# A change to a kernel

A Trainium2 kernel in raw Bass. Each change is traced through the code before it is run; then its result is given, and at the end why.

## The inputs

From the reference program:

~~~python
kernel_name = 'mk_flamingo_gated_d1_seqx_r4_e1a205'
~~~

The reference program's inputs, by name, type and shape:

~~~text
x: float32 [128, 128, 256]
ctx_1024: float32 [128, 128, 256]
g_xattn: float32 [1]
g_ffn: float32 [1]
L0_xattn_wq: float32 [256, 256]
L0_xattn_wk: float32 [256, 256]
L0_xattn_wv: float32 [256, 256]
L0_xattn_wo_w: float32 [256, 256]
L0_xattn_wo_b: float32 [256]
L0_ffn_w_router: float32 [256, 16]
L0_ffn_w_fc: float32 [16, 256, 128]
L0_ffn_w_gate: float32 [16, 256, 128]
L0_ffn_w_proj: float32 [16, 128, 256]
~~~

## The kernel

This version passes the check below. Parts that the changes do not touch are left out, as marked.

~~~python
from contextlib import ExitStack
import numpy as np
import concourse.bass as bass
from concourse import mybir
F32 = mybir.dt.float32
F32R = mybir.dt.float32r
BF16 = mybir.dt.bfloat16
I32 = mybir.dt.int32
ALU = mybir.AluOpType
ACT = mybir.ActivationFunctionType
AX_X = mybir.AxisListType.X
P = 128
SEQS, SEQ, DIM = 128, 128, 256
# ... lines 14 to 16 left out
KC = DIM // P
PAIRS = SEQS // 2
UNITS = 8
EXPERTS, TOPK, HID = 16, 2, 128
CAP = TOPK * SEQ // EXPERTS
SLOTS = EXPERTS * CAP
GROUP = P // CAP
GROUPS = SEQS // GROUP
EPS = 1e-5
FAR = float(2.0 ** 100)
EARLY = SEQS - 4
QB = SEQ // 32
def wait_for(eng, sem, value):
    if isinstance(value, int) and value <= 0:
        return
    eng.wait_ge(sem, value)
class Pair:
# ... lines 34 to 43 left out
    def par(self):
        return self.c % 2
    @property
    def half(self):
        return self.i + self.c // 2
    @property
    def beyond(self):
        return self.i * 2 + self.c - PAIRS if isinstance(self.i, int) else -1
    @property
    def real(self):
        return not isinstance(self.i, int) or 0 <= self.i * 2 + self.c < PAIRS
    def landed(self):
        return (self.half + 1) * 16
def attention_block(nc, ctx, T, D):
    def sb(name, shape, dt=F32):
        return ctx.enter_context(nc.sbuf_tensor(name, shape, dt))
    def pb(name):
# ... lines 61 to 73 stand in the diff
    sin = sb("sin_sb", [P, SEQ])
    band_f = sb("band_f", [P, SEQ])
# ... lines 76 to 82 stand in the diff
    stats2 = sb("stats2", [P, 2, 6])
# ... lines 84 to 90 left out
    rstd2 = sb("rstd2", [P, 2])
# ... lines 92 to 110 stand in the diff
    q_lo = sb("q_lo", [P, 2, KC, 2, 2, SEQ], F32R)
# ... lines 112 to 120 left out
    x1 = sb("x1", [P, 2, 2, DIM])
    xn2 = sb("xn2", [P, 2, 2, DIM])
# ... lines 123 to 129 stand in the diff
    names = ("consts_in wproj_in w_split gate_tanh setup_dve setup_pool tb_done "
             "ln_stats ln_aggr rstd_done off_done ve_done xn_done xb_done "
             "tx_done xt_hi_done xt_lo_done ct_hi_done ct_lo_done qt_done kt_done v_done "
             "q_scaled k_scaled q_rotated k_rotated q_head_done q_rest_done q_hi_done q_lo_done k_hi_done k_lo_done v_ready "
             "scores_done part_done turned_done neg_done shift_done shifted probs_done "
# ... lines 135 to 141 stand in the diff
    xr_in = [sem("xr_in0"), sem("xr_in1")]
    x1_out = [sem("x1_out0"), sem("x1_out1")]
    xn2_out = [sem("xn2_out0"), sem("xn2_out1")]
# ... lines 145 to 157 stand in the diff
        for k, name in enumerate(("wq", "wk", "wv", "wo")):
            sp.dma_start(stage[:, k], D[name].rearrange("(k p) e -> p k e", p=P)).then_inc(M["wproj_in"], 16)
        for dst, name in ((cos, "cos"), (sin, "sin"), (band_f, "band"), (qmask, "qmask"), (ident, "ident"),
                          (own, "own")):
            sp.dma_start(dst[:], D[name]).then_inc(M["consts_in"], 16)
        sp.dma_start(wr[:, :, 0:EXPERTS], D["w_router"].rearrange("(k p) e -> p k e", p=P)).then_inc(M["consts_in"], 16)
# ... lines 164 to 169 stand in the diff
                           D[name][:, k * P:(k + 1) * P].rearrange("e c n -> c e n"))
                          for k in range(KC) for f, name in enumerate(("w_gate", "w_fc"))]
        expert_weights.append((flat[:, KC * half:].rearrange("p (e n) -> p e n", e=EXPERTS),
                               D["w_proj"].rearrange("e h c -> h e c")))
        def step(s):
# ... lines 175 to 180 left out
            if n.real:
                wait_for(sp, M["ct_lo_done"], (n - 1).n)
                sp.dma_start(c_in_sb[:, n.par:n.par + 1].rearrange("p o k b t -> p o (k b t)"),
                             D["ctx_t"][bass.ds(n.n, 1)].rearrange("o p f -> p o f")).then_inc(c_in[n.par], 16)
            n = s
            if n.real:
# ... lines 187 to 199 stand in the diff
                sp.dma_start(D["x1_d"][:, bass.ds(n.n * 2, 2)], x1[:, n.par]).then_inc(x1_out[n.par], 16)
                sp.wait_ge(M["xn2_done"], (n + 1).n)
                sp.dma_start(D["xn2_d"][:, bass.ds(n.n * 2, 2)], xn2[:, n.par]).then_inc(xn2_out[n.par], 16)
        run(sp, step)
        for q in x1_out + xn2_out:
            sp.wait_ge(q, 16 * (PAIRS // 2))
    @block.gpsimd
    def _(pool):
        pool.memset(mhalf[:], -0.5).then_inc(M["setup_pool"], 1)
# ... lines 209 to 214 stand in the diff
            for b in range(2):
                last = pool.tensor_tensor(xb[:, b], xr_sb[:, n.par, b], tb[:], ALU.add)
            last.then_inc(M["xb_done"], 1)
        def scale_of_norm(n):
            pool.wait_ge(M["ln_aggr"], (n + 1).n)
            wait_for(pool, M["xn_done"], n.n)
            pool.sem_inc(M["pool_passed"], 1)
            pool.tensor_scalar(ve[:], mv[:, :, 1], EPS, None, ALU.add).then_inc(M["ve_done"], 1)
            pool.tensor_scalar(nm[:], mv[:, :, 0], -1.0, None, ALU.mult)
            pool.wait_ge(M["ve_done"], (n + 1).n)
            pool.tensor_tensor(rstd[:], ve[:], mhalf[:], ALU.pow).then_inc(M["rstd_done"], 1)
            pool.wait_ge(M["rstd_done"], (n + 1).n)
            pool.tensor_tensor(off[:], nm[:], rstd[:], ALU.mult).then_inc(M["off_done"], 1)
# ... lines 228 to 255 left out
        def scale_of_norm2(n):
            pool.wait_ge(M["ln2_aggr"], (n + 1).n)
            wait_for(pool, M["xn2_done"], n.n)
            pool.sem_inc(M["pool_passed"], 1)
            pool.tensor_scalar(ve2[:], mv2[:, :, 1], EPS, None, ALU.add).then_inc(M["ve2_done"], 1)
            pool.tensor_scalar(nm2[:], mv2[:, :, 0], -1.0, None, ALU.mult)
            pool.wait_ge(M["ve2_done"], (n + 1).n)
# ... lines 263 to 280 stand in the diff
    @block.scalar
    def _(act):
# ... lines 283 to 289 stand in the diff
            wait_for(act, M["pv_done"], (seq(n, b) - 2) * 4 + i + 1)
            act.activation(probs_t[:, b, i].rearrange("p j q -> p (j q)"), ST[i][:], ACT.Exp) \
# ... lines 292 to 300 left out
        def context_head(n):
            wait_for(act, M["v_done"], n.n)
            act.wait_ge(c_in[n.par], n.landed())
            act.activation(ct_hi[:].rearrange("p k b t -> p (k b t)"),
                           c_in_sb[:, n.par].rearrange("p k b t -> p (k b t)"), ACT.Copy).then_inc(M["ct_hi_done"], 1)
# ... lines 306 to 355 left out
        def normed2(n):
            act.wait_ge(M["off2_done"], (n + 1).n)
            wait_for(act, xn2_out[n.par], (n - 2).landed())
            for b in range(2):
# ... lines 360 to 365 stand in the diff
            if (s + 2).real:
# ... lines 367 to 374 stand in the diff
                copy_out_t(s, 0)
            if (s - 2).real:
                copy_normed2_t(s - 2)
            if (s + 1).real:
                key_head(s + 1)
                query_head(s + 1)
                masked_heads(s + 1)
# ... lines 382 to 413 stand in the diff
                dve.wait_ge(M["scores_done"], seq(n, b) * 4 + i + 1)
                dve.tensor_reduce(part_max[:, i, 0], ST[i][:].rearrange("p (c l) -> p c l", l=32), AX_X, ALU.max,
# ... lines 416 to 458 left out
            dve.sem_inc(M["dve_passed"], 1)
# ... lines 460 to 474 left out
        def residual_stats(n):
# ... lines 476 to 481 left out
            dve.sem_inc(M["dve_passed"], 1)
# ... lines 483 to 485 left out
        def keep_logits(n):
            dve.wait_ge(M["lg_done"], (n + 1).n)
# ... lines 488 to 511 stand in the diff
            if (s - 1).real:
# ... lines 513 to 527 stand in the diff
                norm_stats(s + 3)
# ... lines 529 to 534 left out
            if s.real:
# ... lines 536 to 553 stand in the diff
            pe.matmul(out, ll, rh, start=False, stop=False)
            return pe.matmul(out, lh, rl, start=False, stop=last)
        def scores(n, b):
            if b == 0:
                for done in ("q_hi_done", "q_lo_done", "k_hi_done", "k_lo_done"):
                    pe.wait_ge(M[done], (n + 1).n)
# ... lines 560 to 594 left out
        def untranspose(n, b):
            pe.wait_ge(M["ot_copied"], n.n * 2 + b + 1)
            if b == 0:
                wait_for(pe, M["logits_done"], (n - 1).n)
# ... lines 599 to 604 stand in the diff
        def transposes(F, src):
            for k in range(KC):
                for b in range(2):
# ... lines 608 to 624 stand in the diff
            wait_for(pe, M["v_ready"], n.n)
            transposes(F0, xn).then_inc(M["tx_done"], 1)
        def normed2_t(n):
            pe.wait_ge(M["xn2_done"], (n + 1).n)
            pe.wait_ge(M["at_lo_done"], (n + 2).n if (n + 1).real else PAIRS)
# ... lines 630 to 639 left out
            pe.sem_inc(M["pe_passed"], 1)
# ... lines 641 to 663 left out
        def output_projection(n, b):
# ... lines 665 to 669 left out
                    pe.wait_ge(M["k_scaled"], (n + 3).n)
# ... lines 671 to 676 stand in the diff
# ... lines 677 to 716 left out
# ... lines 717 to 840 stand in the diff
# ... lines 841 to 855 left out
    def slot(self, ring):
# ... lines 857 to 859 left out
    def landed(self, ring, each=16):
        return (self.n // ring + 1) * each
def expert_block(nc, ctx, T, D):
    LOAD, HEAD, PICK, DISPATCH, GATE, HIDDEN, OUTPUT, FETCH, COLLECT = -14, -11, -10, -9, 0, 2, 3, 13, 15
    FIRST, LAST = LOAD, SEQS + COLLECT
    def sb(name, shape, dt=F32):
        return ctx.enter_context(nc.sbuf_tensor(name, shape, dt))
    def sem(name):
        return ctx.enter_context(nc.semaphore(name))
    def pb(name):
        return ctx.enter_context(nc.psum_tensor(name, [P, 512], F32))
    tiles = T["scaled"][:].rearrange("p b e -> p (b e)").rearrange("p (n c) -> p n c", c=DIM)
    x_in_sb, xr = tiles[:, 0:4], tiles[:, 4:8]
# ... lines 873 to 880 left out
# ... lines 881 to 893 stand in the diff
    x1_in = [sem(f"x1_in{r}") for r in range(4)]
    eo_out = [sem(f"eo_out{r}") for r in range(3)]
    y_out = [sem(f"y_out{r}") for r in range(4)]
# ... lines 897 to 900 left out
    block = ctx.enter_context(nc.Block())
# ... lines 902 to 920 left out
    def _(sp):
        def step(unit, on):
            n = unit(LOAD)
            if on(LOAD):
                wait_for(sp, M["x_hi_done"], n.n - 3)
                wait_for(sp, M["x_lo_done"], n.n - 3)
                sp.dma_start(x_in_sb[:, n.turn(4):n.turn(4) + 1], D["xn2_d"][:, bass.ds(n.n, 1)]) \
                    .then_inc(x_in[n.turn(4)], 16)
            n = unit(FETCH)
            if on(FETCH):
                wait_for(sp, y_out[n.turn(4)], (n - 4).landed(4))
                sp.dma_start(xr[:, n.turn(4):n.turn(4) + 1], D["x1_d"][:, bass.ds(n.n, 1)]) \
                    .then_inc(x1_in[n.turn(4)], 16)
            n = unit(COLLECT)
            if on(COLLECT):
                sp.wait_ge(M["out_done"], n.n + 1)
                sp.dma_start(D["out"][bass.ds(n.n, 1)].rearrange("b t c -> t b c"),
                             xr[:, n.turn(4):n.turn(4) + 1]).then_inc(y_out[n.turn(4)], 16)
        run_flat(sp, step)
        for r, q in enumerate(y_out):
            sp.wait_ge(q, 16 * len(range(r, SEQS, 4)))
    @block.gpsimd
    def _(pool):
# ... lines 944 to 949 stand in the diff
                for k, dst in ((0, first), (1, second)):
                    pool.indirect_dma_start(
                        out=dst[:, n.turn(3)], out_offset=None,
                        in_=D["eo_d"][n.group].rearrange("r e c -> (r e) c"),
                        in_offset=bass.IndirectOffsetOnAxis(ap=collect_row[:, k, n.n:n.n + 1], axis=0)) \
                        .then_inc(rows_in[n.turn(3)], 16)
        run_flat(pool, step)
    @block.scalar
    def _(act):
        def step(unit, on):
# ... lines 960 to 987 left out
            if on(DISPATCH):
                act.wait_ge(M["ds_done"], n.n + 1)
                wait_for(act, M["gu_done"], (n.group - 1) * GROUP)
                act.activation(tokens(s_hi, n), DS[n.slot(2)][:].rearrange("p (k e s) -> p (k e) s", k=KC, s=CAP),
                               ACT.Copy).then_inc(M["s_hi_done"], 1)
# ... lines 993 to 999 stand in the diff
                wait_for(dve, M["eo_done"], n.n - 1)
                dve.tensor_tensor(flat(h_lo[:, n.slot(2)]), HT[n.slot(2)][:, 0:2 * P],
                                  flat(h_hi[:, n.slot(2)]).bitcast(F32), ALU.subtract).then_inc(M["h_lo_done"], 1)
# ... lines 1003 to 1017 left out
                dve.tensor_tensor(gate[:, n.slot(2)], gate[:, n.slot(2)], gu[:, :, 1], ALU.mult).then_inc(M["hid_done"], 1)
# ... lines 1019 to 1038 left out
    def _(pe):
        def split_matmul(out, lhs, rhs, first=True, last=True):
# ... lines 1041 to 1044 left out
        def step(unit, on):
            n = unit(OUTPUT)
            if on(OUTPUT):
# ... lines 1048 to 1050 left out
                for e in range(2):
                    at = n.j * (2 * DIM) + e * DIM
# ... lines 1053 to 1064 left out
            if on(GATE):
# ... lines 1066 to 1068 left out
                for e in range(2):
                    at = n.j * (4 * HID) + e * 2 * HID
# ... lines 1071 to 1077 left out
            if on(DISPATCH):
# ... lines 1079 to 1082 left out
                slot = n.slot(4)
# ... lines 1084 to 1090 left out
def flamingo_kernel(nc, D):
    with ExitStack() as outer:
        def sb(name, shape, dt=F32):
            return outer.enter_context(nc.sbuf_tensor(name, shape, dt))
        D["x1_d"] = nc.dram_tensor("x1_d", [P, SEQS, DIM], F32).ap()
        D["xn2_d"] = nc.dram_tensor("xn2_d", [P, SEQS, DIM], F32).ap()
        D["eo_d"] = [nc.dram_tensor(f"eo_d{g}", [P, EXPERTS, DIM], F32).ap() for g in range(GROUPS)]
        T = {"gates": sb("gates", [P, 4]), "logits": sb("logits", [P, SEQS, EXPERTS])}
# ... lines 1099 to 1119 stand in the diff
    import concourse.bacc as bacc
    from concourse.bass_utils import run_bass_kernel_spmd
    a = {k: np.ascontiguousarray(v) for k, v in inputs.items()}
# ... lines 1123 to 1128 left out
    at = np.arange(P)
# ... lines 1130 to 1146 left out
    D = {n: nc.dram_tensor(n, v.shape, F32, kind="ExternalInput").ap() for n, v in arrays.items()}
    D["out"] = nc.dram_tensor("out", [SEQS, SEQ, DIM], F32, kind="ExternalOutput").ap()
# ... lines 1149 to 1151 left out
~~~

## The check

Each version is built for the chip and then run in the instruction-level simulator with its race detector on. The run must end, and the outputs must be finite and agree with the reference within bounds. A version can fail by a data race, a semaphore race, a deadlock, NaN or inf, wrong values, a read of memory that it has not written, or a refusal by the build. The simulator fills memory that was never written with NaN and refuses most reads of bytes that still belong to an earlier tile. The race detector takes semaphore waits and drains, with what follows from them, as order. Queue order serves between TensorE's matmuls and transposes, except in the row-tile case below; on another engine it does not order a compute instruction's write after an earlier compute instruction's read, whatever the distance. It also counts as data races, when nothing orders them, two engines on one PSUM bank and 32-partition quadrant, reads included; two matmuls from different row tiles of one tiling mode into one bank and quadrant; and two Pool instructions in which different Q7 cores both read or both write the same 16 partitions, the cores being counted from each operand's start partition. A wait on an engine's compute instruction covers its earlier compute instructions. Most reads of SBUF or PSUM bytes last written under another tensor's name are refused, padding included.

## Change 1, to the kernel above

~~~diff
--- before.py
+++ after.py
@@ -61,13 +61,33 @@
         return ctx.enter_context(nc.psum_tensor(name, [P, 512], F32))
     def sem(name):
         return ctx.enter_context(nc.semaphore(name))
-    x_in_sb = sb("x_in_sb", [P, 2, 2, DIM])
-    c_in_sb = sb("c_in_sb", [P, 2, KC, 2, SEQ])
+    used = [0]
+    def shared(name, shape, dt=F32):
+        at = T["arena"] + 4 * used[0]
+        used[0] += int(np.prod(shape[1:]))
+        return nc.alloc_sbuf_tensor_at(name, shape, dt, offset=at)
+    x_in_sb = shared("x_in_sb", [P, 2, 2, DIM])
+    c_in_sb = shared("c_in_sb", [P, 2, KC, 2, SEQ])
+    w_hi = shared("w_hi", [P, 3, KC, DIM], F32R)
+    w_lo = shared("w_lo", [P, 3, KC, DIM], F32R)
+    xn = shared("xn", [P, 2, DIM])
+    xt_hi = shared("xt_hi", [P, KC, 2, SEQ], F32R)
+    xt_lo = shared("xt_lo", [P, KC, 2, SEQ], F32R)
+    ct_hi = shared("ct_hi", [P, KC, 2, SEQ], F32R)
+    ct_lo = shared("ct_lo", [P, KC, 2, SEQ], F32R)
+    q_cos = shared("q_cos", [P, KC, 2 * SEQ])
+    q_sin = shared("q_sin", [P, KC, 2 * SEQ])
+    k_cos = shared("k_cos", [P, KC, 2 * SEQ])
+    k_sin = shared("k_sin", [P, KC, 2 * SEQ])
+    q_rot = shared("q_rot", [P, KC, 2 * SEQ])
+    q_head = shared("q_head", [P, KC, 2 * SEQ], F32R)
+    q_rest = shared("q_rest", [P, KC, 2 * SEQ])
+    k_rot = shared("k_rot", [P, KC, 2 * SEQ])
     xr_sb = sb("xr_sb", [P, 2, 2, DIM])
     xb = sb("xb", [P, 2, DIM])
     stage = T["w_in"][:, 0:4 * KC * DIM].rearrange("p (a k e) -> p a k e", a=4, k=KC)
-    w_hi = sb("w_hi", [P, 4, KC, DIM], F32R)
-    w_lo = sb("w_lo", [P, 4, KC, DIM], F32R)
+    wo_hi = sb("wo_hi", [P, KC, DIM], F32R)
+    wo_lo = sb("wo_lo", [P, KC, DIM], F32R)
     wr = sb("wr", [P, KC, 32])
     tb = sb("tb", [P, DIM])
     cos = sb("cos_sb", [P, SEQ])
@@ -76,7 +96,7 @@
     band = sb("band_sb", [P, 4, SEQ], BF16)
     qmask = sb("qmask_sb", [P, 2])
     own = sb("own_sb", [P, 4 * QB])
-    ident = sb("ident_sb", [P, P])
+    ident = T["ident"]
     ident_b = sb("ident_b", [P, P], BF16)
     ones = sb("ones_r", [P, P], F32R)
     stats = sb("stats", [P, 2, 6])
@@ -92,19 +112,6 @@
     off2 = sb("off2", [P, 2])
     nm2 = sb("nm2", [P, 2])
     mhalf = sb("mhalf", [P, 2])
-    xn = sb("xn", [P, 2, DIM])
-    xt_hi = sb("xt_hi", [P, KC, 2, SEQ], F32R)
-    xt_lo = sb("xt_lo", [P, KC, 2, SEQ], F32R)
-    ct_hi = sb("ct_hi", [P, KC, 2, SEQ], F32R)
-    ct_lo = sb("ct_lo", [P, KC, 2, SEQ], F32R)
-    q_cos = sb("q_cos", [P, KC, 2 * SEQ])
-    q_sin = sb("q_sin", [P, KC, 2 * SEQ])
-    k_cos = sb("k_cos", [P, KC, 2 * SEQ])
-    k_sin = sb("k_sin", [P, KC, 2 * SEQ])
-    q_rot = sb("q_rot", [P, KC, 2 * SEQ])
-    q_head = sb("q_head", [P, KC, 2 * SEQ], F32R)
-    q_rest = sb("q_rest", [P, KC, 2 * SEQ])
-    k_rot = sb("k_rot", [P, KC, 2 * SEQ])
     k_hi = sb("k_hi", [P, 2, KC, 2, SEQ], F32R)
     k_lo = sb("k_lo", [P, 2, KC, 2, SEQ], F32R)
     q_hi = sb("q_hi", [P, 2, KC, 2, 2, SEQ], F32R)
@@ -123,7 +130,21 @@
     x2t = sb("x2t", [P, KC, 2, SEQ])
     lt_sb = sb("lt_sb", [64, SEQ])
     gates = T["gates"]
-    logits = T["logits"]
+    logits, scaled, prob, total, code, rank = (T[k] for k in ("logits", "scaled", "prob", "total", "code", "rank"))
+    rev = T["rev"]
+    before_f = sb("before_f", [P, P])
+    before = sb("before_b", [P, P], BF16)
+    ones_b = sb("ones_b", [P, P], BF16)
+    peak = sb("peak", [P, 4])
+    same_as = sb("same_as", [P, TOPK, 4, EXPERTS])
+    coded = sb("coded", [P, TOPK, 4, EXPERTS])
+    mark = sb("mark", [P, 4, EXPERTS], BF16)
+    rest = sb("rest", [P, 4, EXPERTS])
+    marks = sb("marks", [P, TOPK, 4, EXPERTS], BF16)
+    ranked = sb("ranked", [P, TOPK, 4, EXPERTS])
+    CH = T["chunks"]
+    raw = T["w_in"][:].rearrange("p (c n) -> p c n", c=CH)
+    heads, rests = (T[k][:].rearrange("p (c n) -> p c n", c=CH) for k in ("we_hi", "we_lo"))
     ST = [pb(f"ST{i}") for i in range(4)]
     PO = pb("PO")
     F0, F1, F2 = pb("F0"), pb("F1"), pb("F2")
@@ -135,7 +156,10 @@
              "pv_done ot_copied o2_done rden_done att_done "
              "at_done at_hi_done at_lo_done wo_done x1_done ln2_stats ln2_aggr ve2_done rstd2_done off2_done xn2_done "
              "x2t_done x2t_copied rt_done lt_copied lg_done logits_done "
-             "dve_passed pe_passed pool_passed soft_step soft_exp").split()
+             "dve_passed pe_passed pool_passed "
+             "peak_done less_done exp_done total_done first_done same1_done code1_done expert1_done mark1_done "
+             "rest_done second_done same2_done code2_done expert2_done marks_done ranks_done ranked_done rank_done "
+             "place_done heads_done rests_done w_landed").split()
     M = {n: sem(n) for n in names}
     x_in = [sem("x_in0"), sem("x_in1")]
     c_in = [sem("c_in0"), sem("c_in1")]
@@ -145,13 +169,21 @@
     def seq(n, b):
         return n.n * 2 + b
     def run(eng, step):
-        for c in range(-4, 2):
+        for c in range(-4, 12):
             step(Pair(0, c))
-        with eng.Fori(1, PAIRS // 2 - 2) as i:
+        with eng.Fori(6, PAIRS // 2 - 2) as i:
             step(Pair(i, 0))
             step(Pair(i, 1))
-        for c in range(PAIRS - 4, PAIRS + 2):
+        for c in range(PAIRS - 4, PAIRS + 9):
             step(Pair(0, c))
+    def quad(s, lag):
+        n = s - lag
+        return n if n.par == 1 and n.real else None
+    def four(a, n):
+        return a[:, bass.ds((n - 1).n * 2, 4)]
+    def each(a):
+        return a.rearrange("p (b o) -> p b o", o=1).broadcast_to([P, 4, EXPERTS])
+    every = rev[:].rearrange("p (o e) -> p o e", o=1).broadcast_to([P, 4, EXPERTS])
     block = ctx.enter_context(nc.Block())
     @block.sync
     def _(sp):
@@ -164,6 +196,8 @@
         sp.dma_start(tb[:], D["wo_b"].partition_broadcast(P)).then_inc(M["consts_in"], 16)
         sp.dma_start(gates[:, 0:1], D["g_xattn"].partition_broadcast(P)).then_inc(M["consts_in"], 16)
         sp.dma_start(gates[:, 1:2], D["g_ffn"].partition_broadcast(P)).then_inc(M["consts_in"], 16)
+        for dst, name in ((rev, "rev"), (before_f, "before"), (T["iota"], "iota_c"), (T["seq_row"], "seq_row")):
+            sp.dma_start(dst[:], D[name]).then_inc(T["tables_in"], 16)
         half = EXPERTS * 2 * HID
         flat = T["w_in"][:]
         expert_weights = [(flat[:, k * half:(k + 1) * half].rearrange("p (e f n) -> p e f n", e=EXPERTS, f=2)[:, :, f],
@@ -187,13 +221,10 @@
                 wait_for(sp, M["xb_done"], (n - 1).n)
                 sp.dma_start(xr_sb[:, n.par], D["x"][bass.ds(n.n * 2, 2)].rearrange("b t c -> t b c")) \
                     .then_inc(xr_in[n.par], 16)
-            if s.beyond == -4:
-                sp.dma_start(T["rev"][:], D["rev"]).then_inc(T["tables_in"], 16)
-                sp.dma_start(T["before_f"][:], D["before"]).then_inc(T["tables_in"], 16)
-            if isinstance(s.i, int) and 0 <= s.c - (PAIRS - 4) < len(expert_weights):
-                dst, src = expert_weights[s.c - (PAIRS - 4)]
-                sp.wait_ge(M["w_split"], 2)
-                sp.dma_start(dst, src).then_inc(T["w_landed"], 16)
+            if isinstance(s.i, int) and 4 <= s.c < 4 + len(expert_weights):
+                dst, src = expert_weights[s.c - 4]
+                sp.wait_ge(M["w_split"], 4)
+                sp.dma_start(dst, src).then_inc(M["w_landed"], 16)
             n = s - 2
             if n.real:
                 sp.wait_ge(M["x1_done"], (n + 1).n)
@@ -209,6 +240,7 @@
         pool.memset(v_aug[:, :, :, :, DK:32], 1.0).then_inc(M["setup_pool"], 1)
         pool.wait_ge(M["setup_pool"], 2)
         pool.wait_ge(M["tb_done"], 1)
+        pool.wait_ge(T["tables_in"], 64)
         def residual(n):
             pool.wait_ge(xr_in[n.par], n.landed())
             wait_for(pool, M["x1_done"], n.n)
@@ -263,18 +295,39 @@
             pool.tensor_tensor(rstd2[:], ve2[:], mhalf[:], ALU.pow).then_inc(M["rstd2_done"], 1)
             pool.wait_ge(M["rstd2_done"], (n + 1).n)
             pool.tensor_tensor(off2[:], nm2[:], rstd2[:], ALU.mult).then_inc(M["off2_done"], 1)
+        def less_peak(n):
+            pool.wait_ge(M["peak_done"], n.half + 1)
+            pool.tensor_tensor(four(scaled, n), four(logits, n), each(peak[:]), ALU.subtract).then_inc(M["less_done"], 1)
+        def code_of(n, k):
+            same, done, read = (("same1_done", "code1_done", "expert1_done"), ("same2_done", "code2_done", "expert2_done"))[k]
+            pool.wait_ge(M[same], n.half + 1)
+            wait_for(pool, M[read], n.half)
+            pool.tensor_tensor(coded[:, k], same_as[:, k], every, ALU.mult).then_inc(M[done], 1)
+        def place_of(n):
+            pool.wait_ge(M["ranked_done"], n.half + 1)
+            pool.tensor_tensor(four(logits, n), ranked[:, 0], ranked[:, 1], ALU.add).then_inc(M["place_done"], 1)
+        def route(s):
+            if quad(s, 4):
+                less_peak(quad(s, 4))
+            if quad(s, 5):
+                code_of(quad(s, 5), 0)
+            if quad(s, 7):
+                code_of(quad(s, 7), 1)
+            if quad(s, 9):
+                place_of(quad(s, 9))
         def step(s):
             if (s - 2).real:
                 scale_of_norm2(s - 2)
-            if (s + 2).real:
-                scale_of_norm(s + 2)
             if (s - 1).real:
                 residual(s - 1)
+            route(s)
             if (s + 1).real:
                 rotate(s + 1, "k")
                 rotate(s + 1, "q")
                 query_rest(s + 1)
                 key_rest(s + 1)
+            if (s + 3).real:
+                scale_of_norm(s + 3)
             if (s + 2).real:
                 context_rest(s + 2)
         run(pool, step)
@@ -283,7 +336,9 @@
         act.wait_ge(M["consts_in"], 16 * 10)
         act.activation(gates[:, 2:4], gates[:, 0:2], ACT.Tanh).then_inc(M["gate_tanh"], 1)
         act.wait_ge(M["wproj_in"], 64)
-        act.activation(w_hi[:].rearrange("p a k e -> p (a k e)"), stage.rearrange("p a k e -> p (a k e)"), ACT.Copy) \
+        act.activation(w_hi[:].rearrange("p a k e -> p (a k e)"), stage[:, 0:3].rearrange("p a k e -> p (a k e)"), ACT.Copy) \
+            .then_inc(M["w_split"], 1)
+        act.activation(wo_hi[:].rearrange("p k e -> p (k e)"), stage[:, 3].rearrange("p k e -> p (k e)"), ACT.Copy) \
             .then_inc(M["w_split"], 1)
         def exp_unit(n, b, i):
             act.wait_ge(M["shifted"], seq(n, b) * 4 + i + 1)
@@ -360,6 +415,17 @@
                 last = act.activation(xn2[:, n.par, b], x1[:, n.par, b], ACT.Identity,
                                       bias=off2[:, b:b + 1], scale=rstd2[:, b:b + 1])
             last.then_inc(M["xn2_done"], 1)
+        def exp_logits(n):
+            act.wait_ge(M["less_done"], n.half + 1)
+            act.activation(four(scaled, n), four(scaled, n), ACT.Exp).then_inc(M["exp_done"], 1)
+        def weight_heads(first, end):
+            if first == 0:
+                act.wait_ge(M["w_landed"], 16 * (2 * KC + 1))
+                act.wait_ge(M["v_done"], PAIRS)
+                act.wait_ge(M["k_lo_done"], PAIRS)
+                act.wait_ge(M["ct_lo_done"], PAIRS)
+            for c in range(first, end):
+                act.activation(heads[:, c], raw[:, c], ACT.Copy).then_inc(M["heads_done"], 1)
         def step(s):
             if (s - 1).real:
                 copy_out_t(s - 1, 1)
@@ -367,8 +433,14 @@
                 normed(s + 2)
             if (s - 2).real:
                 normed2(s - 2)
+            if quad(s, 4):
+                exp_logits(quad(s, 4))
+            if s.beyond == -1:
+                weight_heads(0, 3)
             if (s - 1).real:
                 attention_head(s - 1)
+            if s.beyond == 0:
+                weight_heads(8, 10)
             if s.real:
                 for i in range(4):
                     exp_unit(s, 0, i)
@@ -382,32 +454,38 @@
                 copy_values(s + 1)
             if (s - 2).real:
                 copy_logits_t(s - 2)
+            if s.beyond == -1:
+                weight_heads(3, 8)
+            if s.beyond == 0:
+                weight_heads(10, CH)
             if (s + 1).real:
                 masked_rests(s + 1)
+            if (s + 2).real:
+                context_head(s + 2)
             if s.real:
                 for i in range(4):
                     exp_unit(s, 1, i)
             if (s + 2).real:
-                context_head(s + 2)
                 input_head(s + 2)
-            if s.beyond == 0:
-                early = T["scaled"][:, 0:EARLY].rearrange("p b e -> p (b e)")
-                act.wait_ge(M["soft_step"], 2)
-                act.activation(early, early, ACT.Exp).then_inc(M["soft_exp"], 1)
         run(act, step)
     @block.vector
     def _(dve):
         dve.memset(wr[:, :, EXPERTS:32], 0.0).then_inc(M["setup_dve"], 1)
         dve.memset(ones[:].bitcast(F32), 1.0).then_inc(M["setup_dve"], 1)
         dve.memset(part_max[:, :, 1], 0.0).then_inc(M["setup_dve"], 1)
+        dve.memset(ones_b[:], 1.0).then_inc(M["setup_dve"], 1)
         dve.wait_ge(M["gate_tanh"], 1)
         dve.tensor_scalar(tb[:], tb[:], gates[:, 2:3], None, ALU.mult).then_inc(M["tb_done"], 1)
         dve.tensor_copy(ident_b[:], ident[:]).then_inc(M["setup_dve"], 1)
+        dve.wait_ge(T["tables_in"], 64)
+        dve.tensor_copy(before[:], before_f[:]).then_inc(M["setup_dve"], 1)
         for j in range(4):
             dve.tensor_copy(band[:, j], band_f[:]).then_inc(M["setup_dve"], 1)
-        dve.wait_ge(M["w_split"], 1)
-        dve.tensor_tensor(w_lo[:].rearrange("p a k e -> p (a k e)"), stage.rearrange("p a k e -> p (a k e)"),
+        dve.wait_ge(M["w_split"], 2)
+        dve.tensor_tensor(w_lo[:].rearrange("p a k e -> p (a k e)"), stage[:, 0:3].rearrange("p a k e -> p (a k e)"),
                           w_hi[:].rearrange("p a k e -> p (a k e)").bitcast(F32), ALU.subtract).then_inc(M["w_split"], 1)
+        dve.tensor_tensor(wo_lo[:].rearrange("p k e -> p (k e)"), stage[:, 3].rearrange("p k e -> p (k e)"),
+                          wo_hi[:].rearrange("p k e -> p (k e)").bitcast(F32), ALU.subtract).then_inc(M["w_split"], 1)
         def partial_max(n, b):
             wait_for(dve, M["turned_done"], seq(n, b))
             for i in range(4):
@@ -488,24 +566,78 @@
             dve.tensor_copy(logits[:, bass.ds(n.n * 2, 2), :],
                             F2[:, 256:320].rearrange("p (b e) -> p b e", e=32)[:, :, 0:EXPERTS]) \
                 .then_inc(M["logits_done"], 1)
-        def early_softmax(part):
-            row, early, early_logits = T["row"][:, :, 0:EARLY], T["scaled"][:, 0:EARLY], logits[:, 0:EARLY]
-            def per_seq(a):
-                return a.rearrange("p (b o) -> p b o", o=1).broadcast_to([P, EARLY, EXPERTS])
-            if part == 0:
-                dve.wait_ge(M["logits_done"], EARLY // 2)
-                dve.tensor_reduce(row[:, 0], early_logits, AX_X, ALU.max).then_inc(M["soft_step"], 1)
-            if part == 1:
-                dve.wait_ge(M["soft_step"], 1)
-                dve.tensor_tensor(early, early_logits, per_seq(row[:, 0]), ALU.subtract).then_inc(M["soft_step"], 1)
-            if part == 2:
-                dve.wait_ge(M["soft_exp"], 1)
-                dve.tensor_reduce(row[:, 1], early, AX_X, ALU.add).then_inc(M["soft_step"], 1)
-                dve.wait_ge(M["soft_step"], 3)
-                dve.reciprocal(row[:, 2], row[:, 1]).then_inc(M["soft_step"], 1)
-            if part == 3:
-                dve.wait_ge(M["soft_step"], 4)
-                dve.tensor_tensor(early, early, per_seq(row[:, 2]), ALU.mult).then_inc(M["soft_step"], 1)
+        def find_peak(n):
+            dve.wait_ge(M["logits_done"], (n + 1).n)
+            wait_for(dve, M["less_done"], n.half)
+            dve.tensor_reduce(peak[:], four(logits, n), AX_X, ALU.max).then_inc(M["peak_done"], 1)
+        def find_first(n):
+            dve.wait_ge(M["exp_done"], n.half + 1)
+            dve.tensor_reduce(four(total, n), four(scaled, n), AX_X, ALU.add).then_inc(M["total_done"], 1)
+            dve.tensor_reduce(four(prob[:, 0], n), four(scaled, n), AX_X, ALU.max).then_inc(M["first_done"], 1)
+        def expert_of(n, k):
+            dve.wait_ge(M[("code1_done", "code2_done")[k]], n.half + 1)
+            dve.tensor_reduce(four(code[:, k], n), coded[:, k], AX_X, ALU.max) \
+                .then_inc(M[("expert1_done", "expert2_done")[k]], 1)
+        def compare(n, k):
+            wait_for(dve, M[("code1_done", "code2_done")[k]], n.half)
+            dve.wait_ge(M[("first_done", "second_done")[k]], n.half + 1)
+            dve.tensor_tensor(same_as[:, k], rest[:] if k else four(scaled, n), each(four(prob[:, k], n)), ALU.is_equal)                 .then_inc(M[("same1_done", "same2_done")[k]], 1)
+        def drop_first(n):
+            dve.wait_ge(M["expert1_done"], n.half + 1)
+            wait_for(dve, M["rest_done"], n.half)
+            dve.tensor_tensor(mark[:], every, each(four(code[:, 0], n)), ALU.is_equal).then_inc(M["mark1_done"], 1)
+            dve.wait_ge(M["mark1_done"], n.half + 1)
+            wait_for(dve, M["same2_done"], n.half)
+            wait_for(dve, M["second_done"], n.half)
+            dve.scalar_tensor_tensor(out=rest[:], in0=mark[:], scalar=-4.0, in1=four(scaled, n),
+                                     op0=ALU.mult, op1=ALU.add).then_inc(M["rest_done"], 1)
+        def find_second(n):
+            dve.wait_ge(M["rest_done"], n.half + 1)
+            dve.tensor_reduce(four(prob[:, 1], n), rest[:], AX_X, ALU.max).then_inc(M["second_done"], 1)
+        def mark_both(n):
+            dve.wait_ge(M["expert2_done"], n.half + 1)
+            wait_for(dve, M["ranks_done"], n.half)
+            wait_for(dve, M["ranked_done"], n.half)
+            dve.tensor_tensor(marks[:], rev[:].rearrange("p (k b e) -> p k b e", k=1, b=1)
+                              .broadcast_to([P, TOPK, 4, EXPERTS]),
+                              code[:, :, bass.ds((n - 1).n * 2, 4)].rearrange("p k (b o) -> p k b o", o=1)
+                              .broadcast_to([P, TOPK, 4, EXPERTS]), ALU.is_equal).then_inc(M["marks_done"], 1)
+        def ranks_of(n):
+            dve.wait_ge(M["ranks_done"], n.half + 1)
+            wait_for(dve, M["rank_done"], n.half)
+            wait_for(dve, M["place_done"], n.half)
+            dve.scalar_tensor_tensor(out=ranked[:].rearrange("p k b e -> p (k b e)"), in0=F2[:, 0:TOPK * 4 * EXPERTS],
+                                     scalar=1.0, in1=marks[:].rearrange("p k b e -> p (k b e)"),
+                                     op0=ALU.add, op1=ALU.mult).then_inc(M["ranked_done"], 1)
+        def rank_of(n):
+            dve.wait_ge(M["ranked_done"], n.half + 1)
+            dve.tensor_reduce(rank[:, :, bass.ds((n - 1).n * 2, 4)], ranked[:], AX_X, ALU.add).then_inc(M["rank_done"], 1)
+        def route(s):
+            if quad(s, 3):
+                find_peak(quad(s, 3))
+            if quad(s, 4):
+                find_first(quad(s, 4))
+            if quad(s, 5):
+                expert_of(quad(s, 5), 0)
+            if quad(s, 6):
+                find_second(quad(s, 6))
+            if quad(s, 7):
+                expert_of(quad(s, 7), 1)
+            if quad(s, 9):
+                rank_of(quad(s, 9))
+        def route_marks(s):
+            if quad(s, 5):
+                compare(quad(s, 5), 0)
+            if quad(s, 6):
+                drop_first(quad(s, 6))
+            if quad(s, 7):
+                compare(quad(s, 7), 1)
+            if quad(s, 8):
+                mark_both(quad(s, 8))
+        def weight_rests(first, end):
+            for c in range(first, end):
+                dve.wait_ge(M["heads_done"], c + 1)
+                dve.tensor_tensor(rests[:, c], raw[:, c], heads[:, c].bitcast(F32), ALU.subtract).then_inc(M["rests_done"], 1)
         def step(s):
             if s.real:
                 partial_max(s, 0)
@@ -513,15 +645,18 @@
                 normalise(s - 1, 1)
             if s.real:
                 shift_of(s, 0)
-            if s.beyond == 0:
-                early_softmax(0)
-                early_softmax(1)
+            route_marks(s)
+            if s.beyond == -1:
+                weight_rests(0, 3)
             if (s + 1).real:
                 scale(s + 1, "k")
             if (s - 1).real:
                 attention_rest(s - 1)
             if (s + 1).real:
                 scale(s + 1, "q")
+            if s.beyond == 0:
+                weight_rests(7, 8)
+            route(s)
             if s.real:
                 partial_max(s, 1)
             if (s + 3).real:
@@ -536,18 +671,20 @@
                 normalise(s, 0)
             if (s - 1).real:
                 residual_stats(s - 1)
+            if quad(s, 8):
+                ranks_of(quad(s, 8))
+            if s.beyond == -1:
+                weight_rests(3, 7)
+            if s.beyond == 0:
+                weight_rests(8, CH)
             if (s + 2).real:
                 input_rest(s + 2)
-            if s.beyond == 0:
-                early_softmax(2)
-            if s.beyond == 1:
-                early_softmax(3)
         run(dve, step)
     @block.tensor
     def _(pe):
         pe.wait_ge(M["consts_in"], 16 * 10)
-        pe.wait_ge(M["w_split"], 2)
-        pe.wait_ge(M["setup_dve"], 8)
+        pe.wait_ge(M["w_split"], 4)
+        pe.wait_ge(M["setup_dve"], 10)
         def split_matmul(out, lhs, rhs, first=True, last=True):
             (lh, ll), (rh, rl) = lhs, rhs
             pe.matmul(out, lh, rh, start=first, stop=False)
@@ -599,6 +736,8 @@
                 wait_for(pe, M["at_lo_done"], n.n)
             else:
                 pe.wait_ge(M["att_done"], n.n * 2 + 1)
+                if n.par == 1 and (n - 8).real:
+                    pe.wait_ge(M["ranked_done"], (n - 8).half + 1)
             for i in range(4):
                 last = pe.transpose(F2[:, i * SEQ:(i + 1) * SEQ], out_t[:, b, i], ident[:])
             last.then_inc(M["o2_done"], 1)
@@ -608,17 +747,18 @@
                     last = pe.transpose(F[:, (2 * k + b) * SEQ:(2 * k + b + 1) * SEQ], src[:, b, k * P:(k + 1) * P],
                                         ident[:])
             return last
+        weights = [(w_hi[:, w], w_lo[:, w]) for w in range(3)] + [(wo_hi[:], wo_lo[:])]
         def project(F, w, hi, lo, m):
             for k in range(KC):
                 last = split_matmul(F[:, m * 2 * SEQ:(m + 1) * 2 * SEQ],
-                                    [t[:, w, k, m * P:(m + 1) * P] for t in (w_hi, w_lo)],
+                                    [t[:, k, m * P:(m + 1) * P] for t in weights[w]],
                                     [t[:, k].rearrange("p b t -> p (b t)") for t in (hi, lo)],
                                     k == 0, k == KC - 1)
             return last
         def apply(F, w, hi, lo, b):
             for k in range(KC):
                 last = split_matmul(F[:, b * DIM:(b + 1) * DIM], [t[:, k, b] for t in (hi, lo)],
-                                    [t[:, w, k] for t in (w_hi, w_lo)], k == 0, k == KC - 1)
+                                    [t[:, k] for t in weights[w]], k == 0, k == KC - 1)
             return last
         def inputs_t(n):
             pe.wait_ge(M["xn_done"], (n + 1).n)
@@ -671,6 +811,18 @@
             last = apply(F1, 3, at_hi, at_lo, b)
             if b == 1:
                 last.then_inc(M["wo_done"], 1)
+        def rank(s, n):
+            pe.wait_ge(M["marks_done"], n.half + 1)
+            wait_for(pe, M["ranked_done"], n.half)
+            if s.real:
+                pe.wait_ge(M["att_done"], s.n * 2 + 1)
+            else:
+                pe.wait_ge(M["logits_done"], PAIRS)
+            one, two = (marks[:, k].rearrange("p b e -> p (b e)") for k in range(TOPK))
+            width = 4 * EXPERTS
+            pe.matmul(F2[:, 0:width], before[:], one, start=True, stop=True)
+            pe.matmul(F2[:, width:2 * width], ones_b[:], one, start=True, stop=False)
+            pe.matmul(F2[:, width:2 * width], before[:], two, start=False, stop=True).then_inc(M["ranks_done"], 1)
         def step(s):
             if s.real:
                 scores(s, 0)
@@ -717,124 +869,9 @@
             if s.real:
                 values_unit(s, 1, 2)
                 values_unit(s, 1, 3)
+            if quad(s, 8):
+                rank(s, quad(s, 8))
         run(pe, step)
-def routing_block(nc, ctx, T, D):
-    def sb(name, shape, dt=F32):
-        return ctx.enter_context(nc.sbuf_tensor(name, shape, dt))
-    def sem(name):
-        return ctx.enter_context(nc.semaphore(name))
-    NB = 32
-    BANKS = SEQS // NB
-    scaled, row = T["scaled"], T["row"]
-    equal = sb("equal", [P, TOPK, SEQS, EXPERTS])
-    chosen = sb("chosen", [P, TOPK, SEQS, EXPERTS], BF16)
-    prob = sb("prob", [P, TOPK, SEQS])
-    equal_b = sb("equal_b", [P, SEQS, EXPERTS], BF16)
-    rev_b = sb("rev_b", [P, EXPERTS], BF16)
-    rev_e = sb("rev_e", [P, TOPK, SEQS], BF16)
-    rank = sb("rank", [P, TOPK, SEQS])
-    kept = sb("kept", [P, TOPK, SEQS])
-    slot = sb("slot", [P, TOPK, SEQS])
-    seq_row = sb("seq_row_sb", [P, SEQS])
-    rev, before_f = T["rev"], T["before_f"]
-    before = sb("before_b", [P, P], BF16)
-    ones = sb("ones_b", [P, P], BF16)
-    ranks = [ctx.enter_context(nc.psum_tensor(f"ranks{i}", [P, 512], F32)) for i in range(TOPK * BANKS)]
-    logits, gates = T["logits"], T["gates"]
-    place, collect_row, weight = T["place"], T["collect_row"], T["weight"]
-    CH = T["chunks"]
-    w_hi, w_lo, w_in = [T[w][:].rearrange("p (c n) -> p c n", c=CH) for w in ("we_hi", "we_lo", "w_in")]
-    consts2_in = sem("consts2_in")
-    heads_done, rests_pool = sem("heads_done"), sem("rests_pool")
-    step_done, exp_done, tables_done, ranks_done = sem("step_done"), sem("exp_done"), sem("tables_done"), sem("ranks_done")
-    block = ctx.enter_context(nc.Block())
-    def per_seq(a):
-        return a.rearrange("p (b o) -> p b o", o=1).broadcast_to([P, SEQS, EXPERTS])
-    @block.sync
-    def _(sp):
-        sp.dma_start(T["iota"][:], D["iota_c"]).then_inc(consts2_in, 16)
-        sp.dma_start(T["ident2"][:], D["ident"]).then_inc(consts2_in, 16)
-        sp.dma_start(seq_row[:], D["seq_row"]).then_inc(consts2_in, 16)
-    @block.scalar
-    def _(act):
-        act.wait_ge(step_done, 2)
-        late = scaled[:, EARLY:SEQS].rearrange("p b e -> p (b e)")
-        act.activation(late, late, ACT.Exp) \
-            .then_inc(exp_done, 1)
-        act.wait_ge(T["w_landed"], 16 * (2 * KC + 1))
-        for c in range(CH):
-            act.activation(w_hi[:, c], w_in[:, c], ACT.Copy).then_inc(heads_done, 1)
-    @block.gpsimd
-    def _(pool):
-        for c in range(CH):
-            pool.wait_ge(heads_done, c + 1)
-            pool.tensor_tensor(w_lo[:, c], w_in[:, c], w_hi[:, c].bitcast(F32), ALU.subtract).then_inc(rests_pool, 1)
-        pool.wait_ge(rests_pool, CH)
-        pool.wait_ge(consts2_in, 48)
-    @block.tensor
-    def _(pe):
-        pe.wait_ge(tables_done, 2)
-        pe.wait_ge(step_done, 10)
-        for c in range(BANKS):
-            one = chosen[:, 0, c * NB:(c + 1) * NB].rearrange("p b e -> p (b e)")
-            pe.matmul(ranks[c][:, 0:NB * EXPERTS], before[:], one, start=True, stop=True)
-            last = pe.matmul(ranks[BANKS + c][:, 0:NB * EXPERTS], ones[:], one, start=True, stop=False)
-        last.then_inc(ranks_done, 1)
-        pe.wait_ge(step_done, 16)
-        for c in range(BANKS):
-            two = chosen[:, 1, c * NB:(c + 1) * NB].rearrange("p b e -> p (b e)")
-            last = pe.matmul(ranks[BANKS + c][:, 0:NB * EXPERTS], before[:], two, start=False, stop=True)
-        last.then_inc(ranks_done, 1)
-    @block.vector
-    def _(dve):
-        count = [0]
-        def then(instruction):
-            count[0] += 1
-            instruction.then_inc(step_done, 1)
-            dve.wait_ge(step_done, count[0])
-        dve.memset(ones[:], 1.0).then_inc(tables_done, 1)
-        dve.wait_ge(T["tables_in"], 32)
-        dve.tensor_copy(before[:], before_f[:]).then_inc(tables_done, 1)
-        dve.tensor_copy(rev_b[:], rev[:]).then_inc(tables_done, 1)
-        dve.wait_ge(tables_done, 3)
-        late, late_row, late_logits = scaled[:, EARLY:SEQS], row[:, :, EARLY:SEQS], logits[:, EARLY:SEQS]
-        def per_late(a):
-            return a.rearrange("p (b o) -> p b o", o=1).broadcast_to([P, SEQS - EARLY, EXPERTS])
-        then(dve.tensor_reduce(late_row[:, 0], late_logits, AX_X, ALU.max))
-        then(dve.tensor_tensor(late, late_logits, per_late(late_row[:, 0]), ALU.subtract))
-        dve.wait_ge(exp_done, 1)
-        then(dve.tensor_reduce(late_row[:, 1], late, AX_X, ALU.add))
-        then(dve.reciprocal(late_row[:, 2], late_row[:, 1]))
-        then(dve.tensor_tensor(late, late, per_late(late_row[:, 2]), ALU.mult))
-        all_rev = rev_b[:].rearrange("p (o e) -> p o e", o=1).broadcast_to([P, SEQS, EXPERTS])
-        for k in range(TOPK):
-            then(dve.tensor_reduce(prob[:, k], scaled[:], AX_X, ALU.max))
-            then(dve.tensor_tensor(equal_b[:], scaled[:], per_seq(prob[:, k]), ALU.is_equal))
-            then(dve.tensor_tensor(equal_b[:], equal_b[:], all_rev, ALU.mult))
-            then(dve.tensor_reduce(rev_e[:, k], equal_b[:], AX_X, ALU.max))
-            then(dve.tensor_tensor(chosen[:, k], all_rev, per_seq(rev_e[:, k]), ALU.is_equal))
-            if k == 0:
-                then(dve.scalar_tensor_tensor(out=scaled[:].rearrange("p b e -> p (b e)"),
-                                              in0=chosen[:, 0].rearrange("p b e -> p (b e)"), scalar=-4.0,
-                                              in1=scaled[:].rearrange("p b e -> p (b e)"),
-                                              op0=ALU.mult, op1=ALU.add))
-        then(dve.tensor_scalar(weight[:], prob[:], gates[:, 3:4], None, ALU.mult))
-        for k in range(TOPK):
-            dve.wait_ge(ranks_done, k + 1)
-            for c in range(BANKS):
-                last = dve.scalar_tensor_tensor(
-                    out=equal[:, k, c * NB:(c + 1) * NB].rearrange("p b e -> p (b e)"),
-                    in0=ranks[k * BANKS + c][:, 0:NB * EXPERTS], scalar=1.0,
-                    in1=chosen[:, k, c * NB:(c + 1) * NB].rearrange("p b e -> p (b e)"),
-                    op0=ALU.add, op1=ALU.mult)
-            then(last)
-            then(dve.tensor_reduce(rank[:, k], equal[:, k], AX_X, ALU.add))
-        then(dve.tensor_tensor(place[:], equal[:, 0], equal[:, 1], ALU.add))
-        then(dve.tensor_scalar(kept[:], rank[:], float(CAP), float(EXPERTS), ALU.min, ALU.mult))
-        then(dve.tensor_tensor(slot[:], kept[:], rev_e[:], ALU.subtract))
-        dve.wait_ge(consts2_in, 48)
-        then(dve.tensor_tensor(collect_row[:], slot[:],
-                               seq_row[:].rearrange("p (o b) -> p o b", o=1).broadcast_to([P, TOPK, SEQS]), ALU.add))
 LOOP = 2 * GROUP
 class Unit:
     def __init__(self, i, c):
@@ -881,13 +918,14 @@
     eo = sb("eo", [P, 3, 2, DIM])
     first = sb("first", [P, 3, DIM])
     second = sb("second", [P, 3, DIM])
-    ident, iota = T["ident2"], T["iota"]
-    place, collect_row, weight = T["place"], T["collect_row"], T["weight"]
+    ident, iota = T["ident"], T["iota"]
+    place, collect_row, weight = T["logits"], T["code"][:].bitcast(I32), T["prob"]
+    kept, share = T["rank"], T["total"]
     half = EXPERTS * 2 * HID
     w_gu = [T[w][:, 0:KC * half].rearrange("p (k n) -> p k n", k=KC) for w in ("we_hi", "we_lo")]
     w_down = [T[w][:, KC * half:] for w in ("we_hi", "we_lo")]
     names = ("x_hi_done x_lo_done pick_done ds_done s_hi_done s_lo_done gu_done gate_done "
-             "hid_done ht_done h_hi_done h_lo_done eo_done eo_copied y_part_done out_done").split()
+             "share_done weight_done kept_done slot_done collect_done hid_done ht_done h_hi_done h_lo_done eo_done eo_copied y_part_done out_done").split()
     M = {n: sem(n) for n in names}
     x_in = [sem(f"xn2_in{r}") for r in range(4)]
     rows_in = [sem(f"rows_in{r}") for r in range(3)]
@@ -944,6 +982,7 @@
         def step(unit, on):
             n = unit(FETCH)
             if on(FETCH):
+                pool.wait_ge(M["collect_done"], 1)
                 for r, q in enumerate(eo_out):
                     pool.wait_ge(q, len(range(r, (n.group + 1) * GROUP, 3)) * 16)
                 wait_for(pool, M["out_done"], n.n - 2)
@@ -993,7 +1032,23 @@
         run_flat(act, step)
     @block.vector
     def _(dve):
+        def rows_and_weights():
+            def by_rank(a):
+                return a.rearrange("p (o b) -> p o b", o=1).broadcast_to([P, TOPK, SEQS])
+            dve.reciprocal(share[:], T["total"][:]).then_inc(M["share_done"], 1)
+            dve.tensor_scalar(kept[:], T["rank"][:], float(CAP), float(EXPERTS), ALU.min, ALU.mult) \
+                .then_inc(M["kept_done"], 1)
+            dve.wait_ge(M["kept_done"], 1)
+            dve.tensor_tensor(kept[:], kept[:], T["code"][:], ALU.subtract).then_inc(M["slot_done"], 1)
+            dve.wait_ge(M["share_done"], 1)
+            dve.scalar_tensor_tensor(out=weight[:], in0=T["prob"][:], scalar=T["gates"][:, 3:4], in1=by_rank(share[:]),
+                                     op0=ALU.mult, op1=ALU.mult).then_inc(M["weight_done"], 1)
+            dve.wait_ge(M["slot_done"], 1)
+            dve.tensor_tensor(collect_row[:], kept[:], by_rank(T["seq_row"][:]), ALU.add).then_inc(M["collect_done"], 1)
+            dve.wait_ge(M["weight_done"], 1)
         def step(unit, on):
+            if unit(GATE).n == 0:
+                rows_and_weights()
             n = unit(HIDDEN)
             if on(HIDDEN):
                 dve.wait_ge(M["h_hi_done"], n.n + 1)
@@ -1099,21 +1154,19 @@
         size = KC * EXPERTS * 2 * HID + EXPERTS * DIM
         T["chunks"] = size // 1024
         T["scaled"] = sb("scaled", [P, SEQS, EXPERTS])
-        T["row"] = sb("row", [P, 3, SEQS])
-        T["rev"], T["before_f"] = sb("rev_sb", [P, EXPERTS]), sb("before_f", [P, P])
+        T["prob"], T["total"] = sb("prob", [P, TOPK, SEQS]), sb("total", [P, SEQS])
+        T["code"], T["rank"] = sb("code", [P, TOPK, SEQS]), sb("rank", [P, TOPK, SEQS])
+        T["rev"], T["seq_row"] = sb("rev_sb", [P, EXPERTS]), sb("seq_row_sb", [P, SEQS])
         T["tables_in"] = outer.enter_context(nc.semaphore("tables_in"))
-        T["w_landed"] = outer.enter_context(nc.semaphore("w_landed"))
-        T["iota"], T["ident2"] = sb("iota_sb", [P, SLOTS]), sb("ident2", [P, P])
+        T["iota"], T["ident"] = sb("iota_sb", [P, SLOTS]), sb("ident_sb", [P, P])
+        raw_at = -(-nc.sbuf_base // 32) * 32
+        T["arena"] = raw_at + 4 * size
+        sb("slab", [P, 2 * size])
+        T["w_in"] = nc.alloc_sbuf_tensor_at("w_in", [P, size], F32, offset=raw_at)
+        T["we_lo"] = nc.alloc_sbuf_tensor_at("we_lo", [P, size], F32R, offset=raw_at)
+        T["we_hi"] = nc.alloc_sbuf_tensor_at("we_hi", [P, size], F32R, offset=T["arena"])
         with ExitStack() as ctx:
-            T["w_in"] = ctx.enter_context(nc.sbuf_tensor("w_in", [P, size], F32))
             attention_block(nc, ctx, T, D)
-        T["we_lo"] = sb("we_lo", [P, size], F32R)
-        T["we_hi"] = sb("we_hi", [P, size], F32R)
-        T["place"] = T["logits"]
-        T["collect_row"] = sb("collect_row", [P, TOPK, SEQS], I32)
-        T["weight"] = sb("weight", [P, TOPK, SEQS])
-        with ExitStack() as ctx:
-            routing_block(nc, ctx, T, D)
         with ExitStack() as ctx:
             expert_block(nc, ctx, T, D)
 def kernel(**inputs):
~~~

### Trace

1. Hunks in order.
 - Attention allocations: x_in_sb to k_rot become fixed-offset tensors in an arena; wo_hi and wo_lo are split off; ident comes from T.
 - Routing tiles (peak, same_as, coded, mark, rest, marks, ranked) and 22 semaphores are added; soft_step and soft_exp go.
 - `run`: prologue c = -4..11, Fori 6..29, epilogue c = 60..72. Helpers `quad`, `four`, `each` are added.
 - SP: four tables on tables_in; the five expert weights load at c = 4..8 on w_landed.
 - Pool: less_peak, code_of, place_of; scale_of_norm moves to s+3.
 - ACT: exp_logits, weight_heads; context_head moves earlier.
 - DVE: setup copies, routing functions, weight_rests.
 - PE: `rank` into F2, a ranked_done wait in untranspose, new counts.
 - The routing block is removed; the expert block gets rows_and_weights; the outer allocation gets slab, w_in, we_lo and we_hi at fixed offsets.

2. Arena layout. size = 2*16*256 + 16*256 = 12288 floats, so CH = 12 chunks of 1024. In floats: x_in_sb 0, c_in_sb 1024, w_hi 2048, w_lo 3584, xn 5120, xt_hi 5632, xt_lo 6144, ct_hi 6656, ct_lo 7168, q_cos 7680, q_sin 8192, k_cos 8704, k_sin 9216, q_rot 9728, q_head 10240, q_rest 10752, k_rot 11264..11776. All fit within 12288. we_hi covers the same bytes, and we_lo covers w_in. `rests[:, c]` overwrites exactly the raw chunk it reads, after heads_done c+1, so the in-place form holds. Each reader uses the name of the last writer.

3. Setup counts. w_split: ACT adds 2, DVE waits for 2 and adds 2; PE and SP wait for 4. setup_dve: wr, ones, part_max, ones_b, ident_b, before and four band copies make 10, PE's new number. consts_in: six tables, w_router, tb and two gates make 10 DMAs, 160. tables_in: 4 DMAs, 64. w_landed: 2*2+1 = 5 DMAs, 80. These agree.

4. Routing over quads. For n = 1, `n.half + 1` is 1; for n = 63 it is 32. The last trip, s = 72, gives quad(72, 9) = 63, so all 128 sequences are written. WAR waits: peak waits for less_done, same_as for code1_done or code2_done, coded for expert1_done or expert2_done, rest for same2_done and second_done, marks for ranks_done and ranked_done, ranked for rank_done and place_done. Each names the previous reader. Is the unnormalised second choice right? The first becomes 1 - 4 = -3, below every other positive exp; the division by total comes later in weight. It holds.

5. F2. `rank` opens columns 0:128, then 128:256 with start=True, then adds to the latter. The Trainium skill's PSUM page says a first_mm clears bits over the whole bank but not data; the first group is already complete, and the third matmul finds its columns' bits set by the second. Could untranspose(s,1) in the next step overwrite F2 under ranks_of? For s = 9, untranspose(9,1) waits `ranked_done, (n - 8).half + 1` = 1, the count for quad 1. normed2_t waits for at_lo_done of the pair after its own (`PAIRS` for the last), so its F2 work follows. At s = 65 and beyond, `pe.wait_ge(M["logits_done"], PAIRS)` clears the last logits read. Closed.

6. Expert block. kept, share, weight and collect_row reuse rank, total, prob and code under their own names, each in-place step separated by a wait. Pool waits for collect_done, issued after the weight instruction, so a reader behind rows_in is covered for weight. The body of run_flat is left out, but `D["eo_d"][n.group]` indexes a Python list, so units there are plain integers and `unit(GATE).n == 0` holds once.

7. When does weight_heads run? ACT has `if s.beyond == -1: weight_heads(0, 3)`. The intended trip is s = 63: Pair(0, 63).beyond = 63 - 64 = -1. There v_done, k_lo_done and ct_lo_done at 64 are all reachable, from work of steps 61 and 62. In the prologue c goes up to 11, so beyond is at most -53 and nothing fires.
 What does the Fori body give? The property reads `return self.i * 2 + self.c - PAIRS if isinstance(self.i, int) else -1`. The conditional binds last, so a Pair whose i is the loop variable returns exactly -1. That the loop variable is not an int is shown by `real`, which treats non-int i as the loop case. Hence `s.beyond == -1` is true for both Pair(i, 0) and Pair(i, 1), and weight_heads(0, 3) and (3, 8) are traced into the loop body on ACT. DVE likewise gets weight_rests(0, 3) and (3, 7). The old comparisons were with -4, 0 and 1, which the sentinel never meets.

8. First loop trip, i = 6, s = 12. ACT does copy_out_t(11,1), normed(14), normed2(10), then weight_heads(0, 3): `act.wait_ge(M["w_landed"], 80)` can be met, since the five loads were issued at c = 4..8. Next is `act.wait_ge(M["v_done"], PAIRS)`, 64. v_done counts one per pair: context_head(n) waits for n.n and copy_values(s+1) uses the pair one ahead. At step 12 PE can have produced about 13.
 Can PE reach 64 without ACT? scores(13,0) waits for q_hi_done and k_hi_done at 14, and the ACT step that makes pair 13's `masked_heads(s + 1)` and `key_head(s + 1)` stands behind the blocked wait; exp_unit(12, ...) stands there too. PE stalls within about one step, v_done stays far below 64, and ACT never passes.

9. The others follow. DVE at step 12 reaches `dve.wait_ge(M["heads_done"], 1)` in weight_rests(0, 3), and heads_done is still 0. Pool then lacks DVE's scale(13), and SP lacks later releases. No engine outside this cycle can raise v_done. The cycle depends on no timing.

10. Other places. scale_of_norm(s+3) follows norm_stats(s+3) of the same DVE step, and its xn_done wait is met by normed(s+2) earlier in ACT's step; no extra cycle appears. context_head before exp_unit(s,1) needs v_done for s+1, already needed by copy_values. In the prologue the routing waits are met by the same or an earlier step.

11. Weighing. Arena, F2 and in-place reuse close. The sentinel -1 of `beyond` places the end-of-kernel wait for 64 inside the first loop trip, certain on every schedule, and before any overwrite of the arena can take place. The forecast is a deadlock at s = 12, with ACT on v_done and DVE on heads_done.

Verdict before the run: it deadlocks (chance of passing: 3 in 100).

### Result

The version deadlocked.

~~~text
DeadlockException: Deadlock detected!
simulate(): machine quiescent with 8 timeline(s) still parked — deadlock:
  Core 0: ACT waits for PE, PE waits for ACT.
  The program has branches, so an instruction said to be still to come may never run.
  Core 0: ACT is stuck at I-2129 (EventSemaphore, just before kernel.py:428): v_done (Sem122) is 13 and must be >= 64. PE I-7452 (Matmult, kernel.py:692) would add 1, but comes 68 instructions after I-7375, where PE is stuck; 4 more instructions would add to it.
  Core 0: PE is stuck at I-7375 (EventSemaphore, just before kernel.py:729): probs_done (Sem140) is 96 and must be >= 97. ACT I-2150 (Activation, kernel.py:346) would add 1, but comes 8 instructions after I-2129, where ACT is stuck; 47 more instructions would add to it.
  Core 0: DVE is stuck at I-3762 (TensorTensor, kernel.py:640): heads_done (Sem185) is 0 and must be >= 1. ACT I-2130 (Activation, kernel.py:428) would add 1, but comes 1 instruction after I-2129, where ACT is stuck; 27 more instructions would add to it.
  Core 0: PL is stuck at I-950 (RegisterAlu, just before kernel.py:271): k_scaled (Sem124) is 13 and must be >= 14. DVE I-3774 (TensorTensor, kernel.py:524) would add 1, but comes 6 instructions after I-3762, where DVE is stuck; 4 more instructions would add to it.
  Core 0: SP is stuck at I-17086 (FusedRegOps, just before kernel.py:212): xn_done (Sem113) is 15 and must be >= 16. ACT I-2117 (Activation, kernel.py:408) adds 1 on each pass of its loop, an
~~~

## Trying a fix

Step 7 found the fault and step 8 the stall: ACT's v_done, 13 of 64, is its `PAIRS` wait inside the first loop trip, and DVE's heads_done, 0 of 1, follows from it. A loop trip's `beyond` must match neither new comparison; one property serves ACT and DVE.

~~~diff
--- before.py
+++ after.py
@@ -49,5 +49,5 @@
     @property
     def beyond(self):
-        return self.i * 2 + self.c - PAIRS if isinstance(self.i, int) else -1
+        return self.i * 2 + self.c - PAIRS if isinstance(self.i, int) else -PAIRS
     @property
     def real(self):
~~~

With -64 for a loop trip, neither `s.beyond == -1` nor `s.beyond == 0` holds in the loop; both hold once, at s = 63 and s = 64 of the epilogue. There the three waits for 64 count work of steps 61 and 62. The risk is what the deadlock hid: arena overwrites against left-out readers, the routing in later trips, and the expert block. The printed waits appear to cover these, so passing is likelier. Chance of passing: 77 in 100.

The patched version passed the check.

The run confirms the cause: with the sentinel changed, the program ends and the check finds no second fault, though no chip ran it. The patch cures the fault; it adds no wait and gives up nothing of the change. The value -64 is also that of `Pair(0, 0)`, which no printed comparison meets. The forecast's doubts about left-out readers, the routing and the expert block are settled for the simulator.

## Why change 1 failed

The code supplies the rule: a loop's body is traced one time for all its passes, so a test on a sentinel is decided when the kernel is built, and the guarded block enters each pass or none. Before the change only the compared constants, -4, 0 and 1, protected these lines. A chip would hang too: the Trainium skill's page on hangs lists an unsatisfiable set of semaphore waits as a cause.

The trace in hindsight. The forecast was right, and step 7 decided it by evaluating `beyond` for a non-int i. Steps 8 and 9 match the message.

Step 8 names scores(13,0) first, but PE is reported as short of probs_done, the `exp_unit(12, ...)` dependence that the step also gives.

Step 5 is false in "opens columns 0:128, then 128:256": width is 4 * 16 = 64, so the ranges are 0:64 and 64:128. Its conclusion about bits is unaffected.

Step 6 rested on the left-out run_flat, inferring integers from list indexing. The patched version leaves those lines as they are and passes, so the simulator bears the inference out.

To carry over. When a change adds a comparison on a property that returns a sentinel inside a runtime loop, evaluate the property for the loop case and check that the test is false there unless the block belongs in every pass, above all where the guarded block waits for an end-of-kernel count.
